# A change to a kernel

A Trainium2 kernel in raw Bass. Each change is traced through the code before it is run; then its result is given, and at the end why.

## The inputs

From the reference program:

~~~python
kernel_name = 'mk_xattn_ffn_d2_seqx_r4_86fa63'
~~~

The reference program's inputs, by name, type and shape:

~~~text
x: float32 [2, 1024, 256]
ctx_1024: float32 [2, 77, 256]
mask_Bx1x1xS2_ik0: int32 [2, 1, 1, 77]
L0_xattn_Wq: float32 [256, 256]
L0_xattn_bq: float32 [256]
L0_xattn_Wk: float32 [256, 256]
L0_xattn_bk: float32 [256]
L0_xattn_Wv: float32 [256, 256]
L0_xattn_bv: float32 [256]
L0_xattn_Wo: float32 [256, 256]
L0_xattn_bo: float32 [256]
L0_ffn_Wq: float32 [256, 1024]
L0_ffn_bq: float32 [1024]
L0_ffn_Wk: float32 [256, 1024]
L0_ffn_bk: float32 [1024]
L0_ffn_Wv: float32 [256, 1024]
L0_ffn_bv: float32 [1024]
L0_ffn_Wr: float32 [256, 16]
L0_ffn_br: float32 [16]
L0_ffn_Wo: float32 [256, 256]
L0_ffn_bo: float32 [256]
L1_ffn_w_router: float32 [256, 8]
L1_ffn_w1: float32 [8, 256, 1024]
L1_ffn_b1: float32 [8, 1024]
L1_ffn_w2: float32 [8, 1024, 256]
L1_ffn_b2: float32 [8, 256]
~~~

## The kernel

This version passes the check below. Parts that the changes do not touch are left out, as marked.

~~~python
from contextlib import ExitStack
import concourse.bass as bass
from concourse import mybir
ALU = mybir.AluOpType
ACT = mybir.ActivationFunctionType
AX = mybir.AxisListType
F32 = mybir.dt.float32
F32R = mybir.dt.float32r
BF16 = mybir.dt.bfloat16
I32 = mybir.dt.int32
U32 = mybir.dt.uint32
P = 128
B, S, D = 2, 1024, 256
KD = D // P
T = B * S // P
CH = 4
NC = T // CH
CW = CH * P
# ... lines 19 to 40 left out
class Link:
    def __init__(self, eng, sem):
        self.eng, self.sem, self.n, self.reg = eng, sem, 0, 0
    def __call__(self, ins, held=None):
# ... lines 45 to 47 left out
        if held is not None and not isinstance(self.reg, int):
# ... lines 49 to 58 left out
def cross_attention(nc, top, t, io):
    with ExitStack() as ctx:
        def sb(name, shape, dt=F32):
            return ctx.enter_context(nc.sbuf_tensor(name, shape, dt))
        def sem(name):
            return top.enter_context(nc.semaphore(name))
        NT = T // B
        W = B * P
# ... lines 67 to 69 left out
        x_all, ident = t["x_all"], t["ident"]
        xv = x_all[:].rearrange("p (b t) r -> p b t r", b=B)
        wk = sb("a_wk", [P, KD, KD, 2, P])
        wq, wv, wo = (sb(f"a_{n}", [P, KD, D]) for n in ("wq", "wv", "wo"))
# ... lines 74 to 98 left out
        psS = [ctx.enter_context(nc.psum_tensor(f"a_psS{m}", [P, 2, 512], F32)) for m in range(2)]
        psT = ctx.enter_context(nc.psum_tensor("a_psT", [P, 2, 512], F32))
        psX = ctx.enter_context(nc.psum_tensor("a_psX", [P, 2, W], F32))
        psQ = ctx.enter_context(nc.psum_tensor("a_psQ", [P, KD, W], F32))
# ... lines 103 to 124 left out
        def upto(eng, s, i, per, c):
            if not isinstance(i, int) or per * i + c > 0:
                eng.wait_ge(s, i * per + c)
        def reads(n):
            return min(n + 2, NT) + max(n - 2, 0) if isinstance(n, int) else n * 2
# ... lines 130 to 133 left out
        def _(sp):
# ... lines 135 to 164 left out
        def _(act):
# ... lines 166 to 169 left out
            act.dma_start(wq[:], io["xa_wq"]).then_inc(w_in, 16)
# ... lines 171 to 175 left out
            def copy_x(i, n):
                upto(act, xT_ps, i, 2, n + 1)
                act.copy(xnT[:], psX[:]).then_inc(x_read, 1)
            def query_high(i, n):
                upto(act, q_ps, i, 2, n + 1)
                upto(act, q_in, i, 2 * MOVES, MOVES * n)
                for m in range(KD):
                    ins = act.activation(qhi[:, m], psQ[:, m], ACT.Identity, bias=bq[:, m:m + 1], scale=1.0)
                ins.then_inc(q_hi, 1)
            def copy_h(i, n):
                upto(act, h_ps, i, 2, n + 1)
                act.copy(hT[:], psQ[:]).then_inc(h_sb, 1)
# ... lines 188 to 192 left out
            def normalise(i, n):
                upto(act, rstd_ready, i, 4, 2 * n + 2)
                upto(act, xT_ps, i, 2, n)
                for b in range(B):
                    xc = xv[:, b, 2 * i + n, 0:D] if isinstance(i, int) else \
# ... lines 198 to 220 left out
            def body(i):
                for g in range(2 * U):
                    c, u = divmod(g, U)
                    n = 2 * i + c if isinstance(i, int) else 2
                    if u == 0 and n >= 2:
                        copy_h(i, c - 2)
                    if not (isinstance(i, int) and 2 * U * i + g < LAG):
                        copy_p(i, g - LAG)
                    upto(act, sub_done, i, 2 * U, g + 1)
                    if u in BY_HEAD:
                        upto(act, pT_ps, i, 2 * U, g + 1 - U)
                        for head in range(HH):
                            a, j = divmod(head, GH)
                            ins = act.activation(pr[:, u, head * L:(head + 1) * L], psS[u % KD][:, a, j * L:(j + 1) * L],
# ... lines 235 to 254 left out
            token_tiles(0, 0, CH, lambda k: psS[0][:, k], 0)
            copy_p(end, -1)
            act.wait_ge(gx_ps, 2)
            token_tiles(1, 0, CH, lambda k: psS[1][:, k], 0)
            copy_h(end, -1)
            act.wait_ge(gx_ps, 3)
            for b in range(B):
                token_tiles(b, CH, NT - 1, lambda k: psS[k][:, b, 0:(NT - 1 - CH) * P], 1)
# ... lines 263 to 265 left out
        def _(pool):
# ... lines 267 to 291 left out
            link(pool.memset(ident[:], 0.0))
            pool.affine_select(out=ident[:], in_=ident[:], compare_op=ALU.not_equal, fill=1.0, base=0,
# ... lines 294 to 307 left out
            def body(i):
                for g in range(2 * U):
                    c, u = divmod(g, U)
                    n = 2 * i + c if isinstance(i, int) else 2
                    if u == 0:
                        upto(pool, xn_ready, i, 2, c + 1)
                        xc = xv[:, :, 2 * i + c, 0:D] if isinstance(i, int) else \
# ... lines 315 to 323 left out
                    if isinstance(i, int) and n == NT - 2:
                        (scale_queries, heads_constants, slot_constants, column_constants)[u]()
                    if isinstance(i, int) and n == NT - 1 and u == 1:
# ... lines 327 to 358 left out
            def column_constants():
# ... lines 360 to 362 left out
                pool.memset(t["g_warm"][:], 1.0)
# ... lines 364 to 377 left out
        def _(vec):
# ... lines 379 to 399 left out
            def query_low(i, n):
                upto(vec, q_hi, i, 2, n + 1)
                for m in range(KD):
                    ins = vec.scalar_tensor_tensor(qlo[:, m], psQ[:, m], bq[:, m:m + 1], qhi[:, m],
                                                   ALU.add, ALU.subtract)
                ins.then_inc(q_lo, 1)
            def add_output(i, n):
                upto(vec, o_ps, i, 2, n + 1)
                upto(vec, bo_added, i, 2, n + 1)
                xc = xv[:, :, 2 * i + n, 0:D] if isinstance(i, int) else \
                    xv[:, :, bass.ds(i * 2 + n, 1), 0:D].rearrange("p b a d -> p (b a) d")
                vec.tensor_tensor(xc, psX[:], xc, ALU.add).then_inc(x_read, 1)
# ... lines 412 to 428 left out
            for m in range(KD):
                for a in range(2):
                    ins = vec.scalar_tensor_tensor(kT[:, m, a], psS[m][:, a, 0:B * L].rearrange("p (b l) -> p b l", b=B),
# ... lines 432 to 463 left out
            def body(i):
                start = link.n
                if not isinstance(i, int):
                    link.reg = (i - 1) * per_pair
                for g in range(2 * U):
                    c, u = divmod(g, U)
                    n = 2 * i + c if isinstance(i, int) else 2
                    s4 = psS[u % KD][:, :, 0:GH * L].rearrange("p a (g l) -> p a g l", g=GH)
# ... lines 472 to 483 left out
                    if not (isinstance(i, int) and 2 * U * i + g == 0):
                        sums(i, g - 1)
                    if n == 0 and isinstance(i, int) and u < 3:
# ... lines 487 to 493 left out
                    if u == 3 and isinstance(i, int) and n == NT - 2:
# ... lines 495 to 541 left out
                ins = vec.bn_aggr(t["mv"][:, b * NT + NT - 1, :], final[:, b * NF, :])
            link(ins)
            vec.tensor_scalar(grstd[:, :, NT - 1:], gmv[:, :, NT - 1:, 1], EPS, None, ALU.add).then_inc(g_var, 1)
            vec.wait_ge(g_rstd, 3)
            gate_normalise([NT - 1, T - 1], 2 * CH - B)
            vec.wait_ge(gx_ps, 4)
            last = psT[:, 1, 0:KD * P].rearrange("p (k w) -> p k w", k=KD)
            vec.tensor_copy(xnT2[:, :, B * S - P:], last).then_inc(gx_dve, 1)
            link(vec.tensor_reduce(part[:, :, 1, 2], last, AX.X, ALU.add))
            vec.wait_ge(gx_sb, KD * (2 + B + 1))
            link(vec.tensor_reduce(mean[:], part[:, :, :, 0:3], AX.X, ALU.add))
            vec.tensor_scalar(mean16[:], mean[:].unsqueeze(3).to_broadcast([P, KD, B, H2]), 1.0 / S, None, ALU.mult)
        @block.tensor
        def _(pe):
            def transpose_x(i, n):
                upto(pe, xn_ready, i, 2, n + 1)
                for k in range(KD):
                    for b in range(B):
                        ins = pe.transpose(psX[:, k, b * P:(b + 1) * P], xn[:, b, k * P:(k + 1) * P], ident[:])
                ins.then_inc(xT_ps, 1)
            def query(i, n):
                for m in range(KD):
                    for k in range(KD):
                        ins = pe.matmul(psQ[:, m], wq[:, k, m * P:(m + 1) * P], xnT[:, k],
                                        start=(k == 0), stop=(k == KD - 1))
                ins.then_inc(q_ps, 1)
            def transpose_p(i, g):
                if isinstance(i, int) and i == g == 0:
                    pe.wait_ge(vblk_ready, U)
                upto(pe, pn_ready, i, 2 * U, g + 1)
                upto(pe, pT_sb, i, 2 * U, g)
                for c in range(VC):
                    ins = pe.transpose(wide(psT)[:, c * P:(c + 1) * P], pr[:, g % U, c * VR:(c + 1) * VR], ident[:])
                ins.then_inc(pT_ps, 1)
            def values(i, n, m):
                upto(pe, pT_sb, i, 2 * U, (n + 1) * U - (KD - 1 - m))
                for b in range(B):
                    for c in range(VC):
                        ins = pe.matmul(psQ[:, m, b * P:(b + 1) * P], vblk[:, b, m, c, :],
                                        pT[:, n % 2, m, c, b * P:(b + 1) * P], start=(c == 0), stop=(c == VC - 1))
                if m == KD - 1:
                    ins.then_inc(h_ps, 1)
            def output(i, n):
                for b in range(B):
                    for m in range(KD):
# ... lines 587 to 592 stand in the diff
                    for k in range(KD):
                        ins = pe.matmul(psS[m][:, a, 0:B * L].rearrange("p (b l) -> p b l", b=B), wk[:, k, m, a, :],
                                        ctxT[:, :, k, :], start=(k == 0), stop=(k == KD - 1))
            ins.then_inc(k_ps, 1)
            pe.wait_ge(ident_ready, 1)
            transpose_x(0, 0)
            pe.wait_ge(x_read, 1)
            pe.wait_ge(w_in, 32)
            query(0, 0)
            pe.wait_ge(v_in, 32)
            for b in range(B):
                for k in range(KD):
# ... lines 605 to 610 stand in the diff
                b, m = divmod(i, KD)
                if i:
                    pe.wait_ge(vblk_ready, i)
                for c in range(VC):
                    ins = pe.matmul(wide(psT)[:, c * P:(c + 1) * P],
                                    sel[:, c * VR:(c + 1) * VR], v_sb[:, b, m * P:(m + 1) * P], start=True, stop=True)
                ins.then_inc(vrep_ps, 1)
            repeat_values(0)
            transpose_x(0, 1)
            def body(i):
                for g in range(2 * U):
# ... lines 622 to 627 stand in the diff
                    if u == 0:
                        upto(pe, q_in, i, 2 * MOVES, MOVES * (c + 1))
                    upto(pe, exp_done if (g - 2) % U in BY_HEAD else sub_done, i, 2 * U, g - 1)
                    for a in range(2):
                        for part, q in ((kh, qs[c]), (kl, qf[c])):
                            ins = pe.matmul(psS[m][:, a, 0:GH * L], q[:, a, m, b * P:(b + 1) * P],
                                            part[:, m, a, b], start=(part is kh), stop=(part is kl))
                    ins.then_inc(s_ps, 1)
# ... lines 636 to 641 stand in the diff
                    if u == 0 and n + 1 < NT:
                        pe.wait_ge(x_read, reads(i * 2 + c))
                        upto(pe, h_sb, i, 2, c - 1)
                        query(i, c + 1)
                    if u == 1 and n >= 2:
                        pe.wait_ge(x_read, reads(i * 2 + c))
                        upto(pe, h_sb, i, 2, c - 1)
                        output(i, c - 2)
                    if u == 2 and n >= 1:
                        upto(pe, q_lo, i, 2, c + 2 if n + 1 < NT else c + 1)
                        upto(pe, h_sb, i, 2, c - 1)
                        values(i, c - 1, 0)
                    if u == 3 and n >= 1:
                        values(i, c - 1, 1)
                    if u == 3 and n + 2 < NT:
                        pe.wait_ge(x_read, reads(i * 2 + c) + (1 if n >= 2 else 0))
                        transpose_x(i, c + 2)
            iterations(pe, body)
            end = NT // 2
            transpose_p(end, -3)
            pe.wait_ge(x_read, reads(NT))
            pe.wait_ge(h_sb, NT - 1)
            output(end, -2)
            transpose_p(end, -2)
            def transpose_tile(ps, j):
                for k in range(KD):
                    ins = pe.transpose(ps(k), gxn[j][:, k * P:(k + 1) * P], ident[:])
                return ins
            pe.wait_ge(gx_ready, 1)
            for j in range(CH):
                ins = transpose_tile(lambda k: psS[0][:, k, j * P:(j + 1) * P], j)
            ins.then_inc(gx_ps, 1)
            values(end, -1, 0)
            transpose_p(end, -1)
            pe.wait_ge(gx_ready, 2)
            for j in range(CH):
                ins = transpose_tile(lambda k: psS[1][:, k, j * P:(j + 1) * P], CH + j)
            ins.then_inc(gx_ps, 1)
            values(end, -1, 1)
            pe.wait_ge(gx_ready, 3)
            pe.wait_ge(gx_sb, 2 * KD)
            late = NT - 1 - CH
            for j in range(B * late):
                ins = transpose_tile(lambda k: psS[k][:, j // late, j % late * P:(j % late + 1) * P], j)
            ins.then_inc(gx_ps, 1)
# ... lines 687 to 692 stand in the diff
                ins = transpose_tile(lambda k: psT[:, b, k * P:(k + 1) * P], 2 * CH - B + b)
            ins.then_inc(gx_ps, 1)
def choose_heads(nc, top, t, io):
    with ExitStack() as ctx:
        def sb(name, shape, dt=F32):
            return ctx.enter_context(nc.sbuf_tensor(name, shape, dt))
        def sem(name):
            return top.enter_context(nc.semaphore(name))
        ident, whead, bqk, bv = t["ident"], t["whead"], t["bqk"], t["bv"]
        fw, mean16, wr, br, bias_all = t["fw"], t["g_mean16"], t["g_wr"], t["g_br"], t["g_bias_all"]
        own_, under, below, code, ramp, off = (t["g_" + n] for n in ("own", "under", "below", "code", "ramp", "off"))
        NI, R = B * NA, B * H2
        head_col = sb("g_head_col", [1, NI], I32)
        dist, e, tmp, same, above = (sb(f"g_{n}", [R, H2]) for n in ("dist", "e", "tmp", "same", "above"))
        ntop, tot, mine, rank = (sb(f"g_{n}", [R, 1]) for n in ("ntop", "tot", "mine", "rank"))
        act8, pick = sb("g_act8", [R, NI]), sb("g_pick", [R, NI])
        biasT = sb("g_biasT", [R, 2, P])
        psG = ctx.enter_context(nc.psum_tensor("g_psG", [R, 512], F32))
        psE = ctx.enter_context(nc.psum_tensor("g_psE", [R, 512], F32))
        psC = ctx.enter_context(nc.psum_tensor("g_psC", [1, 512], F32))
        psB = ctx.enter_context(nc.psum_tensor("g_psB", [P, 2, 512], F32))
        psF = ctx.enter_context(nc.psum_tensor("g_psF", [P, 512], F32))
        names = ("dve", "logit", "shift", "exp", "act_s", "slot_ps", "pick_s", "col_ps", "col_s", "biasT_ps", "biasT_sb", "bsel_ps")
        (dve, logit_ps, shifted, exp_done, act_ready, slot_ps, pick_ready, col_ps, col_ready, biasT_ps, biasT_sb,
         bsel_ps) = (sem("g_" + n) for n in names)
        block = ctx.enter_context(nc.Block())
        def copy_head(eng, copy, i):
            r = eng.value_load(head_col[0:1, i:i + 1], min_val=0, max_val=H2 - 1)
            copy(whead[:, i], fw[:, :, bass.ds(r, 1), :].rearrange("p k a c -> p k (a c)"))
        @block.scalar
        def _(act):
            act.wait_ge(biasT_ps, 1)
            act.copy(biasT[:, 0], psB[0:R, 0, 0:P])
            act.copy(biasT[:, 1, 0:HD2], psB[0:R, 1, 0:HD2]).then_inc(biasT_sb, 1)
            act.wait_ge(shifted, 1)
            act.activation(e[:], dist[:], ACT.Exp, bias=ntop[:], scale=1.0, accum_out=tot[:]).then_inc(exp_done, 1)
            act.wait_ge(col_ready, 1)
            for i in range(1, NI - 2, 2):
                copy_head(act, act.copy, i)
        @block.gpsimd
        def _(pool):
            pool.wait_ge(col_ready, 1)
            for i in range(NI - 2, NI):
                copy_head(pool, pool.tensor_copy, i)
        @block.vector
        def _(vec):
            link = Link(vec, dve)
            vec.wait_ge(logit_ps, 1)
            link(vec.tensor_tensor(dist[:], psG[:, 0:H2], br[:], ALU.add))
            vec.tensor_reduce(ntop[:], dist[:], AX.X, ALU.max, negate=True).then_inc(shifted, 1)
            vec.wait_ge(exp_done, 1)
            link(vec.reciprocal(tot[:], tot[:]))
            link(vec.tensor_scalar(dist[:], e[:], tot[:], None, ALU.mult))
            link(vec.tensor_tensor(tmp[:], dist[:], own_[:], ALU.mult))
            link(vec.tensor_reduce(mine[:], tmp[:], AX.X, ALU.add))
            link(vec.scalar_tensor_tensor(same[:], dist[:], mine[:], under[:], ALU.is_equal, ALU.mult))
            link(vec.scalar_tensor_tensor(above[:], dist[:], mine[:], same[:], ALU.is_gt, ALU.add))
            link(vec.tensor_reduce(rank[:], above[:], AX.X, ALU.add))
            vec.tensor_scalar(act8[:], rank[:].to_broadcast([R, NI]), NA - 0.5, None, ALU.is_lt).then_inc(act_ready, 1)
            vec.wait_ge(slot_ps, 1)
            vec.wait_ge(act_ready, 1)
            vec.scalar_tensor_tensor(pick[:], psE[:, 0:NI], 0.0, act8[:], ALU.is_equal, ALU.mult).then_inc(pick_ready, 1)
            vec.wait_ge(col_ps, 1)
            vec.tensor_tensor(head_col[:], psC[:, 0:NI], off[:], ALU.add).then_inc(col_ready, 1)
            vec.wait_ge(col_ready, 1)
            for i in range(0, NI - 2, 2):
                copy_head(vec, vec.tensor_copy, i)
            vec.wait_ge(bsel_ps, 1)
            vec.tensor_copy(bqk[:], psB[:, 0, 0:NI])
# ... lines 762 to 767 stand in the diff
            ins.then_inc(logit_ps, 1)
# ... lines 769 to 774 stand in the diff
            pe.wait_ge(pick_ready, 1)
            pe.matmul(psC[:, 0:NI], ramp[:, NI:NI + 1], pick[:], start=True, stop=True).then_inc(col_ps, 1)
# ... lines 777 to 784 stand in the diff
            return ctx.enter_context(nc.sbuf_tensor(name, shape, dt))
        def sem(name):
            return top.enter_context(nc.semaphore(name))
        x_all, ident, xnT = t["x_all"], t["ident"], t["xnT"]
        whead, bqk, bv = t["whead"], t["bqk"], t["bv"]
        NI = B * NA
        v_all, bo = sb("h_v_all", [P, NI, S // P, HD2]), sb("h_bo", [P, D])
        NQ = S // P
        KT = S // P
        HK = KT // 2
        QP = 2
        PER = NQ // QP
        NU = NI * NQ
        NG = NU // QP
        LAG = 3
        MOVES = 6 * 16
        hi = [sb(f"h_hi{i}", [P, CW], F32R) for i in range(2)]
        lo = [sb(f"h_lo{i}", [P, CW], F32R) for i in range(2)]
        qs = [sb(f"h_qs{i}", [P, S], F32R) for i in range(2)]
        kh = [sb(f"h_kh{i}", [P, S], F32R) for i in range(2)]
        kl = [sb(f"h_kl{i}", [P, S], F32R) for i in range(2)]
        vs = [sb(f"h_vs{i}", [P, KT, 2, HD2], F32R) for i in range(2)]
        pr = sb("h_p", [P, 4, S])
        nmx, sm, rs = sb("h_nmx", [P, NU]), sb("h_sm", [P, NU]), sb("h_rs", [P, NU])
        pTh = [sb(f"h_pTh{i}", [P, KT, QP * P], F32R) for i in range(2)]
        pTl = [sb(f"h_pTl{i}", [P, KT, QP * P], F32R) for i in range(2)]
        oT = t["oT"]
        olo = sb("h_olo", [HD2, 2, QP * P])
        psS = [ctx.enter_context(nc.psum_tensor(f"h_psS{m}", [P, S], F32)) for m in range(2)]
        psT = [ctx.enter_context(nc.psum_tensor(f"h_psT{m}", [P, HK, P], F32)) for m in range(2)]
        psP = ctx.enter_context(nc.psum_tensor("h_psP", [P, 512], F32))
        psO = ctx.enter_context(nc.psum_tensor("h_psO", [P, 512], F32))
        names = ("bo_in", "qk_ps", "qk_hi", "qk_lo", "vh_ready",
                 "v_ready", "s_ps", "max_ready", "exp_done", "rs_ready", "pn_ready", "pT_ps", "pT_hi", "pT_lo",
                 "o_ps", "o_sb", "v_ps", "v_sb", "olo_s")
        (bo_in, qk_ps, qk_hi, qk_lo, vh_ready, v_ready, s_ps, max_ready,
         exp_done, rs_ready, pn_ready, pT_ps, pT_hi, pT_lo, o_ps, o_sb, v_ps, v_sb,
         olo_ready) = (sem("h_" + n) for n in names)
        bo_added = t["bo_added"]
        qk_in = [sem(f"h_qk_in{c}") for c in range(2)]
        vbank = [b[:, 0:2].rearrange("p a (s d) -> p (a s) d", d=HD2) for b in psT] + \
            [psO[:, 0:NA * HD2].rearrange("p (s d) -> p s d", d=HD2)]
        early = [range(KT + 3 * u - (u > 0), min(KT + 3 * u + 2, 2 * KT)) for u in range(LAG)]
        def upto(eng, s, count):
            if count > 0:
                eng.wait_ge(s, count)
        def place(eng, p, part):
            i, ch = divmod(p, 2)
            cols, low_half, high_half = slice(ch * CW, (ch + 1) * CW), slice(0, HD2), slice(HD2, P)
# ... lines 834 to 839 left out
        def _(sp):
# ... lines 841 to 851 left out
        def _(pool):
# ... lines 853 to 868 left out
        def _(act):
            def project(p, ps=psP):
# ... lines 871 to 896 left out
            for u in range(NU):
# ... lines 898 to 902 left out
                act.activation(pr[:, u % 4], psS[u % 2][:], ACT.Exp, bias=nmx[:, u:u + 1], scale=1.0,
# ... lines 904 to 924 left out
        def _(vec):
            def project(p, ps=psP):
# ... lines 927 to 950 left out
            for u in range(NU):
                i, q = divmod(u, NQ)
                vec.wait_ge(s_ps, u + 1)
                vec.tensor_reduce(nmx[:, u:u + 1], psS[u % 2][:], AX.X, ALU.max, negate=True).then_inc(max_ready, 1)
# ... lines 955 to 972 left out
        def _(pe):
            def project(p, piece, ps=psP):
                i, ch = divmod(p, 2)
                hf, k = divmod(piece, KD)
                if piece == 0 and ps is psP:
                    upto(pe, qk_lo, p)
                cols, at = slice(hf * CW // 2, (hf + 1) * CW // 2), i // NA * S + ch * CW
# ... lines 980 to 983 left out
            def transposes(u):
                for hf in range(2):
                    pe.wait_ge(pn_ready, u + 1)
                    upto(pe, pT_lo, 2 * u + hf - 1)
                    for k in range(HK):
                        ins = pe.transpose(psT[hf][:, k], pr[:, u % 4, (hf * HK + k) * P:(hf * HK + k + 1) * P], ident[:])
# ... lines 990 to 1002 left out
            for p, ps in ((0, psP), (1, psO)):
# ... lines 1004 to 1006 left out
                b, i = divmod(j, KT)
                upto(pe, v_sb, j - 2)
                if j == 2:
                    pe.wait_ge(qk_lo, 2)
                for k in range(KD):
                    ins = pe.matmul(vbank[j % 3],
                                    xnT[:, k, b * S + i * P:b * S + (i + 1) * P],
                                    whead[:, b * NA:(b + 1) * NA, k, 2 * HD2:3 * HD2],
                                    start=(k == 0), stop=(k == KD - 1))
                ins.then_inc(v_ps, 1)
            for j in range(KT):
                project_v(j)
            for u in range(NU):
                i, q = divmod(u, NQ)
                if q == 0:
                    for c in range(2):
                        pe.wait_ge(qk_in[c], MOVES * (i + 1))
                upto(pe, exp_done, u - 1)
                for hf in range(2):
                    for part in (kh, kl):
                        ins = pe.matmul(psS[u % 2][:, hf * CW:(hf + 1) * CW], qs[i % 2][:, q * P:(q + 1) * P],
                                        part[i % 2][:, hf * CW:(hf + 1) * CW], start=(part is kh), stop=(part is kl))
                ins.then_inc(s_ps, 1)
                if u == 0:
                    for piece in range(2 * KD):
                        project(2, piece)
                if u < LAG:
                    for j in early[u]:
                        project_v(j)
                if u == LAG:
                    pe.wait_ge(v_sb, 2 * KT)
                ahead = 2 * i + 3 + q // 4
                if ahead >= 2 * NI:
                    ahead = None
                if ahead:
                    for piece in ((), (), (0, 1), (2, 3))[q % 4]:
                        project(ahead, piece)
                if u >= LAG:
                    transposes(u - LAG)
                if u >= 5:
                    values((u - 5) // 2, (u - 5) % 2)
            transposes(NU - 3)
            values(NG - 3, 1)
            transposes(NU - 2)
            values(NG - 2, 0)
            transposes(NU - 1)
# ... lines 1053 to 1058 stand in the diff
            return ctx.enter_context(nc.sbuf_tensor(name, shape, dt))
        def sem(name):
            return top.enter_context(nc.semaphore(name))
        x_all, ident, table = t["x_all"], t["ident"], t["table"]
        both, ctxs, wr = sb("c_both", [P, B, KD, RW]), sb("c_ctx", [L, B, D]), t["wr"]
        ctxT = both[:, :, :, 0:L]
        ctx_in = sem("c_ctx_in")
        stats = sb("c_stats", [P, 2, CH, 6])
        mv, rstd, oT, wo = t["mv"], t["rstd"], t["oT"], t["wo"]
        mhalf = sb("c_mhalf", [P, CH])
        mv4, rstd4, shift4 = x_all[:, :, D:D + 2], x_all[:, :, D + 1], x_all[:, :, D + 2]
        flat = t["xg"][:].rearrange("p g r -> p (g r)")
        xn = flat[:, 0:2 * CH * D].rearrange("p (s j d) -> p s j d", s=2, j=CH)
        xnT = flat[:, 2 * CH * D:2 * (CH * D + KD * CW)].rearrange("p (s k q) -> p s k q", s=2, k=KD)
        sq = sb("c_sq", [L, 2, CW])
        inner = sb("c_inner", [RW, 2, CW])
        spare = flat[:, 2 * (2 * CH * D):]
        e, first, rank, logit = (spare[:, i * T * NE:(i + 1) * T * NE].rearrange("p (t e) -> p t e", e=NE) for i in range(4))
        oh = sb("c_oh", [P, T + 1, NE], BF16)
        best, tot, low, wgt = (sb(f"c_{n}", [P, T]) for n in ("best", "tot", "low", "wgt"))
        before, ones = sb("c_before", [P, P], BF16), sb("c_ones", [P, P], BF16)
        numi, num = sb("c_numi", [P, P], I32), sb("c_num", [P, P])
        steps, raised = sb("c_steps", [P, NE, T]), sb("c_raised", [P, TG])
        toki, tok1 = sb("c_toki", [P, T], I32), sb("c_tok1", [P, T])
        lower = sb("c_lower", [P, NE, NE])
        fits, shares = sb("c_fits", [P, NE, T]), sb("c_shares", [P, NE, NE])
        tiles, first_slot, ends = (sb(f"c_{n}", [P, NE]) for n in ("tiles", "first_slot", "ends"))
        slotf, group, place = (sb(f"c_{n}", [P, T]) for n in ("slotf", "group", "place"))
        passed = spare[:, 4 * T * NE:4 * T * NE + T * TG].rearrange("p (t g) -> p t g", g=TG)
        here = sb("c_here", [P, T, P], F32R)
        sent, shared = sb("c_sent", [P, T, TG], F32R), sb("c_shared", [P, T, 2, TG], F32R)
        whole, rest = sb("c_whole", [P, T], F32R), sb("c_rest", [P, T])
        empty = sb("c_empty", [P, TG])
        tabf = sb("c_tabf", [1, TABLE])
        done_e = spare[0:1, 4 * T * NE + T * TG:4 * T * NE + (T + NE) * TG].rearrange("p (g e) -> p g e", e=NE)
        stored = sem("c_stored")
        t["landed"], t["ready"] = [sem(f"c_landed{i}") for i in range(NG)], sem("c_ready")
        src, dst, share = t["src"], t["dst"], t["share"]
        psX = ctx.enter_context(nc.psum_tensor("c_psX", [P, KD, CW], F32))
        psH = [ctx.enter_context(nc.psum_tensor(f"c_psH{i}", [RW, CW], F32)) for i in range(2)]
        psO = ctx.enter_context(nc.psum_tensor("c_psO", [P, CH, D], F32))
        psR_bank = ctx.enter_context(nc.psum_tensor("c_psR", [P, 512], F32))
        products = psR_bank[:, 0:2 * T * NE].rearrange("p (t x e) -> p t x e", x=2, e=NE)
        psM, psR = products[:, :, 0], products[:, :, 1]
        psC = ctx.enter_context(nc.psum_tensor("c_psC", [P, 512], F32))
# ... lines 1104 to 1118 left out
        def _(sp):
# ... lines 1120 to 1133 left out
        def _(pool):
# ... lines 1135 to 1170 left out
        def _(act):
            def copy_x(n):
# ... lines 1173 to 1175 left out
                act.copy(xnT[:, n % 2], psX[:]).then_inc(xT_sb, 1)
# ... lines 1177 to 1206 left out
        def _(vec):
# ... lines 1208 to 1247 left out
            vec.tensor_copy(mix[RA:, :, 1], ident[RA:RW, RA:RW].unsqueeze(1).to_broadcast([NE, B, NE]))
# ... lines 1249 to 1357 left out
        def _(pe):
# ... lines 1359 to 1369 left out
            def transpose(n):
# ... lines 1371 to 1373 left out
                for k in range(KD):
                    for j in range(CH):
                        ins = pe.transpose(psX[:, k, j * P:(j + 1) * P], xn[:, n % 2, j, k * P:(k + 1) * P], ident[:])
# ... lines 1377 to 1387 left out
                if n >= 1:
                    pe.wait_ge(x_done, n)
                for j in range(CH):
                    ins = pe.matmul(psO[:, j], inner[0:L, n % 2, j * P:(j + 1) * P], ctxs[:, n // (NC // B)],
                                    start=True, stop=True)
                ins.then_inc(o_ps, 1)
            def route_update(n):
                pe.wait_ge(g_ready, n + 1)
                if n == 0:
                    pe.wait_ge(y_sb, T // 2 - 1)
                for j in range(CH):
                    ins = pe.matmul(products[:, n * CH + j], inner[:, n % 2, j * P:(j + 1) * P], mix[:, n // (NC // B)],
                                    start=True, stop=True)
                ins.then_inc(r_ps, 1)
            pe.wait_ge(consts, 1)
            for k in range(KD):
                ins = pe.matmul(column, full_ones[:], wr[:, k], start=(k == 0), stop=(k == KD - 1))
            ins.then_inc(count_ps, 1)
            pe.wait_ge(t["wo_in"], 16)
            attended(0)
            pe.wait_ge(oh_ready, 1)
            for r in range(1, 5):
                attended(r)
            pe.wait_ge(ctx_in, 48)
            for b in range(B):
                for k in range(KD):
                    ins = pe.matmul(mix_in[:, b], ctxT[:, b, k, :], wrc[:, b, k], start=(k == 0), stop=(k == KD - 1))
            ins.then_inc(count_ps, 1)
            transpose(0)
            attended(5)
            hidden(0)
            attended(6)
            transpose(1)
            attended(7)
            hidden(1)
            pe.wait_ge(oh_ready, 2)
            route_update(0)
            output(0)
            transpose(2)
            hidden(2)
            route_update(1)
            output(1)
            transpose(3)
            hidden(3)
            route_update(2)
# ... lines 1433 to 1438 stand in the diff
            for i in range(T):
# ... lines 1440 to 1458 stand in the diff
            return ctx.enter_context(nc.sbuf_tensor(name, shape, dt))
        def sem(name):
            return top.enter_context(nc.semaphore(name))
        ident, table, xg, w2h, w2l = (t[n] for n in ("ident", "table", "xg", "w2h", "w2l"))
        t["w1h2"], t["w1l2"] = sb("w1h2", [P, KD * FF], F32R), sb("w1l2", [P, KD * FF], F32R)
        bias, dst, share, ready = (t[n] for n in ("bias", "dst", "share", "ready"))
        xn = t["oT"][:, 0:D]
        xh, xl = sb("e_xh", [P, KD, P], F32R), sb("e_xl", [P, KD, P], F32R)
        h = t["oT"][:, D:D + FF].rearrange("p (a f) -> p a f", a=2)
        hh, hl = sb("e_hh", [P, FB, P], F32R), sb("e_hl", [P, FB, P], F32R)
        psX = ctx.enter_context(nc.psum_tensor("e_psX", [P, KD, P], F32))
        psH = [ctx.enter_context(nc.psum_tensor(f"e_psH{i}", [P, 512], F32)) for i in range(2)]
        psT = [ctx.enter_context(nc.psum_tensor(f"e_psT{i}", [P, FB // 2, P], F32)) for i in range(2)]
        psY = ctx.enter_context(nc.psum_tensor("e_psY", [P, 512], F32))
        names = ("xn_s", "xT_ps", "xh_s", "xl_s", "h_ps", "h_sb", "hT_ps", "hh_s", "hl_s",
                 "y_ps", "y_s", "y_done", "out_s", "bias_free")
        (xn_ready, xT_ps, xh_ready, xl_ready, h_ps, h_sb, hT_ps, hh_ready, hl_ready, y_ps, y_sb,
         y_done, out_done, bias_free) = (sem("e_" + n) for n in names)
        in3, low1, low2 = (t[n] for n in ("in3", "low1", "low2"))
        block = ctx.enter_context(nc.Block())
        def upto(eng, s, n, per, c):
            if not isinstance(n, int):
                eng.wait_ge(s, n * per + c)
            elif per * n + c > 0:
                eng.wait_ge(s, per * n + c)
        def load(eng, at, top_value, least=0):
            return eng.value_load(table[0:1, bass.ds(at, 1)], min_val=least, max_val=top_value)
        def tiles(eng, change, body):
            ends = []
            def bounds(n):
                for e in range(len(ends), len(ends) + n):
                    ends.append(load(eng, ENDS + e, MT - (NE - 1 - e), e + 2))
            change(0, bounds)
            body(0, 0, bounds)
            with eng.Fori(1, ends[0]) as g:
                body(g, 0)
            for e in range(1, NE):
                change(e)
                with eng.Fori(ends[e - 1], ends[e]) as g:
                    body(g, e)
        @block.sync
        def _(sp):
            for e in range(2, NE):
                if e + 1 < NE:
                    sp.wait_ge(low1, 2 * e)
# ... lines 1504 to 1513 left out
        def _(pool):
# ... lines 1515 to 1547 left out
        def _(act):
# ... lines 1549 to 1554 left out
            def x_high(g):
                upto(act, xT_ps, g, 1, 1)
                upto(act, h_ps, g, 2, 0)
                act.copy(xh[:], psX[:]).then_inc(xh_ready, 1)
# ... lines 1559 to 1587 left out
        def _(vec):
            def x_low(g):
                upto(vec, xh_ready, g, 1, 1)
                vec.tensor_tensor(xl[:], psX[:], xh[:], ALU.subtract).then_inc(xl_ready, 1)
            def finish(g):
# ... lines 1593 to 1595 left out
                vec.tensor_tensor(psY[:, 0:D], psY[:, 0:D], bias[:, bass.ds((e % NB) * (FF + D) + FF, D)],
                                  ALU.add).then_inc(y_sb, 1)
                upto(vec, y_sb, g, 1, 1)
                vec.scalar_tensor_tensor(row[:, 0:D], psY[:, 0:D], share[:, bass.ds(g, 1)], row[:, 0:D], ALU.mult,
# ... lines 1600 to 1613 left out
            def body(g, e, bounds=None):
# ... lines 1615 to 1618 left out
                    vec.tensor_tensor(h[:, hf], psH[hf][:], bias[:, at:at + 512], ALU.add).then_inc(h_sb, 1)
                x_low(g + 1)
                if bounds:
                    bounds(2)
                if not isinstance(g, int):
                    finish(g - 1)
                for hf in range(2):
                    upto(vec, hh_ready, g, 2, hf + 1)
                    part = slice(hf * FB // 2, (hf + 1) * FB // 2)
                    vec.scalar_tensor_tensor(hl[:, part], psT[hf][:], 0.0, hh[:, part], ALU.max,
                                             ALU.subtract).then_inc(hl_ready, 1)
                if bounds:
                    bounds(4)
            tiles(vec, change, body)
            finish(load(vec, LAST, MT - 1, NE))
        @block.tensor
        def _(pe):
            second_at = pe.alloc_register("e_second_at")
            def transpose_x(g):
                upto(pe, xn_ready, g, 1, 1)
                upto(pe, xl_ready, g, 1, 0)
                for k in range(KD):
                    ins = pe.transpose(psX[:, k], xn[:, k * P:(k + 1) * P], ident[:])
                ins.then_inc(xT_ps, 1)
            def hidden(g, e):
                upto(pe, xl_ready, g, 1, 1)
                for hf in range(2):
                    upto(pe, h_sb, g, 2, 0)
                    for k in range(KD):
                        for n, (x_, w_) in enumerate(((xh, "w1h"), (xl, "w1h"), (xh, "w1l"))):
                            ins = pe.matmul(psH[hf][:], x_[:, k], halves(t[w_ + str(e % 3)][:])[:, k, hf],
                                            start=(k == 0 and n == 0), stop=(k == KD - 1 and n == 2))
                    ins.then_inc(h_ps, 1)
            def transpose_h(g):
                for hf in range(2):
                    upto(pe, h_sb, g, 2, hf + 1)
                    upto(pe, hl_ready, g, 2, 0)
                    for k in range(FB // 2):
                        ins = pe.transpose(psT[hf][:, k], h[:, hf, k * P:(k + 1) * P], ident[:])
                    ins.then_inc(hT_ps, 1)
            def output(g, at):
                upto(pe, hl_ready, g, 2, 2)
                for k in range(FB):
                    for n, (h_, w_) in enumerate(((hh, w2h), (hl, w2h), (hh, w2l))):
                        ins = pe.matmul(psY[:, 0:D], h_[:, k],
# ... lines 1664 to 1673 stand in the diff
                hidden(g, e)
                transpose_x(g + 1)
                if bounds:
                    bounds(3)
                if not isinstance(g, int):
                    output(g - 1, nc.s_assert_within(pe.snap(second_at), 0, FB * D))
                pe.reg_mov(second_at, e % 2 * FB * D)
                if bounds:
                    bounds(2)
                pe.wait_ge(low2, 2 * (e + 1))
                transpose_h(g)
            tiles(pe, change, body)
            output(load(pe, LAST, MT - 1, NE), (NE - 1) % 2 * FB * D)
def halves(w):
    return w.rearrange("p (k h f) -> p k h f", k=KD, h=2)
def half_second(x):
    return slice(x * FB * D // 2, (x + 1) * FB * D // 2)
def staged(t, e, x):
    return t["wst"][:, e % 2, KD * FF + x * FB * D // 2:KD * FF + (x + 1) * FB * D // 2]
def high_first(act, t, e, hf):
    act.wait_ge(t["in1"][e % 2], 16 * (e // 2 + 1))
    act.copy(halves(t[f"w1h{e % 3}"][:])[:, :, hf], halves(t["wst"][:, e % 2, 0:KD * FF])[:, :, hf]).then_inc(t["high1"], 1)
def low_first(pool, t, e, hf):
    pool.wait_ge(t["high1"], 2 * e + hf + 1)
    pool.tensor_tensor(halves(t[f"w1l{e % 3}"][:])[:, :, hf], halves(t["wst"][:, e % 2, 0:KD * FF])[:, :, hf],
                       halves(t[f"w1h{e % 3}"][:])[:, :, hf], ALU.subtract).then_inc(t["low1"], 1)
def high_second(act, t, e, x):
    act.wait_ge(t["in2"][e % 2], 16 * (e // 2 + 1))
    act.copy(t["w2h"][:, e % 2, half_second(x)], staged(t, e, x)).then_inc(t["high2"], 1)
def low_second(vec, t, e, x):
    vec.wait_ge(t["high2"], 2 * e + x + 1)
    vec.tensor_tensor(t["w2l"][:, e % 2, half_second(x)], staged(t, e, x), t["w2h"][:, e % 2, half_second(x)],
                      ALU.subtract).then_inc(t["low2"], 1)
def gather(pool, t, g):
    pool.indirect_dma_start(out=t["xg"][:, g, :], out_offset=None, in_=t["rows"],
                            in_offset=bass.IndirectOffsetOnAxis(ap=t["src"][:, g:g + 1].bitcast(U32), axis=0),
                            bounds_check=B * S - 1, oob_is_err=False).then_inc(t["landed"][g % NG], 16)
def arrived(pool, t, g):
    pool.wait_ge(t["landed"][g % NG], 16 * (g // NG + 1))
    pool.sem_inc(t["ready"], 1)
def fetch_first(sp, t, io, e):
    arrived = t["in1"][e % 2]
    sp.dma_start(t["wst"][:, e % 2, 0:KD * FF], io["m_w1"][e]).then_inc(arrived, 16)
def fetch_bias(sp, t, io, e):
    sp.dma_start(t["bias"][:, e % NB * (FF + D):(e % NB + 1) * (FF + D)], io["m_b"][e]).then_inc(t["in3"][e % NB], 16)
def fetch_second(sp, t, io, e):
    sp.dma_start(t["wst"][:, e % 2, KD * FF:WE], io["m_w2"][e]).then_inc(t["in2"][e % 2], 16)
def program(nc, io):
    with ExitStack() as top:
        def sb(name, shape, dt=F32):
            return top.enter_context(nc.sbuf_tensor(name, shape, dt))
        t = {"x_all": sb("x_all", [P, T, ROW]), "ident": sb("ident", [P, P])}
# ... lines 1726 to 1731 left out
        for name in ("c_in", "high1", "low1", "high2", "low2"):
            t[name] = top.enter_context(nc.semaphore(name))
        for name in ("in1", "in2"):
            t[name] = [top.enter_context(nc.semaphore(f"{name}_{i}")) for i in range(2)]
# ... lines 1736 to 1738 left out
        with ExitStack() as attention:
# ... lines 1740 to 1742 left out
            with ExitStack() as choice:
                R = B * H2
                for name, shape, dt in (("fw", [P, KD, H2, 3 * HD2], F32), ("g_mean16", [P, KD, B, H2], F32),
# ... lines 1746 to 1749 left out
                                        ("g_off", [1, B * NA], F32), ("g_warm", [P, 512], BF16)):
# ... lines 1751 to 1754 left out
        for name, shape, dt in (("wst", [P, 2, WE], F32), ("w1h0", [P, KD * FF], F32R), ("w1l0", [P, KD * FF], F32R),
# ... lines 1756 to 1802 left out
~~~

## The check

Each version is built for the chip and then run in the instruction-level simulator with its race detector on. The run must end, and the outputs must be finite and agree with the reference within bounds. A version can fail by a data race, a semaphore race, a deadlock, NaN or inf, wrong values, a read of memory that it has not written, or a refusal by the build. The simulator fills memory that was never written with NaN and refuses most reads of bytes that still belong to an earlier tile. The race detector takes semaphore waits and drains, with what follows from them, as order. Queue order serves between TensorE's matmuls and transposes, except in the row-tile case below; on another engine it does not order a compute instruction's write after an earlier compute instruction's read, whatever the distance. It also counts as data races, when nothing orders them, two engines on one PSUM bank and 32-partition quadrant, reads included; two matmuls from different row tiles of one tiling mode into one bank and quadrant; and two Pool instructions in which different Q7 cores both read or both write the same 16 partitions, the cores being counted from each operand's start partition. A wait on an engine's compute instruction covers its earlier compute instructions. Most reads of SBUF or PSUM bytes last written under another tensor's name are refused, padding included.

## Change 1, to the kernel above

~~~diff
--- before.py
+++ after.py
@@ -587,6 +587,9 @@
                         ins = pe.matmul(psX[:, b], hT[:, m, b * P:(b + 1) * P], wo[:, m, :],
                                         start=(m == 0), stop=(m == KD - 1))
                 ins.then_inc(o_ps, 1)
+            def unread(n):
+                for _ in range(n):
+                    pe.matmul(psS[0][:, 0, 512 - P:], wq[:, 0, 0:P], wq[:, 0, 0:P], start=True, stop=True)
             pe.wait_ge(c_in, 32)
             for m in range(KD):
                 for a in range(2):
@@ -605,6 +608,7 @@
                     ins = pe.matmul(psT[0:L, 0, b * D:(b + 1) * D], ctxT[:, b, k, :], wv[:, k, :],
                                     start=(k == 0), stop=(k == KD - 1))
             ins.then_inc(v_ps, 1)
+            unread(5)
             pe.wait_ge(consts, 1)
             pe.wait_ge(v_ready, 1)
             def repeat_values(i):
@@ -622,6 +626,10 @@
                     c, u = divmod(g, U)
                     b, m = divmod(u, KD)
                     n = 2 * i + c if isinstance(i, int) else 2
+                    if n == 0 and isinstance(i, int) and u == 0:
+                        unread(6)
+                    if n == 0 and isinstance(i, int) and u == 2:
+                        unread(3)
                     if n == 0 and isinstance(i, int) and u < 2:
                         pe.wait_ge(kh_ready, u + 1)
                         pe.wait_ge(kl_ready, 2 * (u + 1))
@@ -636,6 +644,8 @@
                     if not (isinstance(i, int) and 2 * U * i + g < LAG):
                         transpose_p(i, g - LAG)
                     if n == 0 and isinstance(i, int) and u < 3:
+                        if u == 1:
+                            unread(3)
                         repeat_values(u + 1)
                     if n == 1 and isinstance(i, int) and u == 0:
                         pe.wait_ge(x_rest, 64)
@@ -687,6 +697,7 @@
             pe.wait_ge(h_sb, NT)
             pe.wait_ge(x_read, reads(NT) + 1)
             output(end, -1)
+            unread(10)
             pe.wait_ge(gx_ready, 4)
             pe.wait_ge(pT_sb, U * NT)
             for b in range(B):
@@ -762,6 +773,10 @@
             vec.tensor_copy(bv[0:HD2], psB[0:HD2, 1, 0:NI])
         @block.tensor
         def _(pe):
+            def unread(n):
+                for _ in range(n):
+                    pe.matmul(psF[:], t["g_warm"][:, 0:P], t["g_warm"][:], start=True, stop=True)
+            unread(3)
             for k in range(KD):
                 ins = pe.matmul(psG[:, 0:H2], mean16[:, k].rearrange("p b h -> p (b h)"), wr[:, k, :],
                                 start=(k == 0), stop=(k == KD - 1))
@@ -769,6 +784,7 @@
             pe.transpose(psB[0:R, 0, 0:P], bias_all[:, 0], ident[:])
             pe.transpose(psB[0:R, 1, 0:HD2], bias_all[0:HD2, 1], ident[0:HD2, 0:HD2]).then_inc(biasT_ps, 1)
             pe.matmul(psE[:, 0:NI], ident[0:R, 0:R], code[:].rearrange("p b s -> p (b s)"), start=True, stop=False)
+            unread(8)
             pe.wait_ge(act_ready, 1)
             pe.matmul(psE[:, 0:NI], below[:].rearrange("p b h -> p (b h)"), act8[:], start=False,
                       stop=True).then_inc(slot_ps, 1)
@@ -777,8 +793,7 @@
             pe.wait_ge(biasT_sb, 1)
             pe.matmul(psB[:, 0, 0:NI], biasT[:, 0], pick[:], start=True, stop=True)
             pe.matmul(psB[0:HD2, 1, 0:NI], biasT[:, 1, 0:HD2], pick[:], start=True, stop=True).then_inc(bsel_ps, 1)
-            for _ in range(7):
-                pe.matmul(psF[:], t["g_warm"][:, 0:P], t["g_warm"][:], start=True, stop=True)
+            unread(9)
 def gated_attention(nc, top, t, io):
     with ExitStack() as ctx:
         def sb(name, shape, dt=F32):
@@ -1053,6 +1068,8 @@
             values(NG - 2, 1)
             values(NG - 1, 0)
             values(NG - 1, 1)
+            for _ in range(4):
+                pe.matmul(psP[:, 0:P], ident[:], ident[:], start=True, stop=True)
 def context_mlp(nc, top, t, io):
     with ExitStack() as ctx:
         def sb(name, shape, dt=F32):
@@ -1433,6 +1450,11 @@
             output(2)
             route_update(3)
             output(3)
+            def unread(n):
+                for _ in range(n):
+                    pe.matmul(psX[:, 0], t["w1h0"][:, 0:P], t["w1h0"][:, 0:CW], start=True, stop=True)
+            pe.wait_ge(t["high1"], 1)
+            unread(8)
             pe.wait_ge(consts, 2)
             pe.wait_ge(oh_ready, 3)
             pe.matmul(counts, before[:], oh[:], start=True, stop=False)
@@ -1440,19 +1462,19 @@
                 ins = pe.matmul(counts[:, i + 1:], ones[:], oh[:, i].unsqueeze(1).to_broadcast([P, T - i, NE]),
                                 start=False, stop=(i == T - 1))
             ins.then_inc(count_ps, 1)
-            pe.wait_ge(t["high1"], 1)
-            for _ in range(18):
-                pe.matmul(psX[:, 0], t["w1h0"][:, 0:P], t["w1h0"][:, 0:CW], start=True, stop=True)
+            unread(24)
             pe.wait_ge(sent_ready, 1)
             for i in range(T):
                 if i % CH == 0:
                     pe.wait_ge(here_ready, i // CH + 1)
                 ins = pe.matmul(inverse, here[:, i], sent[:, i], start=(i == 0), stop=(i == T - 1))
             ins.then_inc(inv_ps, 1)
+            unread(7)
             pe.wait_ge(sent_ready, 2)
             for i in range(T):
                 ins = pe.matmul(shares_in, here[:, i], shared[:, i], start=(i == 0), stop=(i == T - 1))
             ins.then_inc(inv_ps, 1)
+            unread(10)
 def experts(nc, top, t, io):
     with ExitStack() as ctx:
         def sb(name, shape, dt=F32):
@@ -1664,10 +1686,15 @@
                                         w_[:].rearrange("p a w -> p (a w)")[:, bass.ds(at + k * D, D)],
                                         start=(k == 0 and n == 0), stop=(k == FB - 1 and n == 2))
                 ins.then_inc(y_ps, 1)
+            def unread(n):
+                for _ in range(n):
+                    pe.matmul(psY[:], t["w1h0"][:, 0:P], t["w1h0"][:, 0:512], start=True, stop=True)
             def change(e, bounds=None):
                 if e == 0:
+                    unread(3)
                     bounds(1)
                     transpose_x(0)
+                    unread(5)
                     bounds(2)
                 pe.wait_ge(low1, 2 * (e + 1))
             def body(g, e, bounds=None):
~~~

### Trace

1. Hunks in order. Every added instruction is a TensorE matmul with `start=True, stop=True` and no increment.
- 587: `unread` in cross_attention writes `psS[0][:, 0, 384:512]`, half 0 of a two-bank tensor, and reads `wq[:, 0, 0:128]` twice.
- 605: `unread(5)` after the `v_ps` increment.
- 622: `unread(6)` at i=0, g=0, and `unread(3)` at g=2, before the score matmuls.
- 636: `unread(3)` at g=1, after the score matmuls.
- 687: `unread(10)` after `output(end, -1)`.
- 762, 769, 777: choose_heads, 3, 8 and 9 matmuls into `psF` from `g_warm`.
- 1053: four matmuls into `psP[:, 0:128]` from `ident`.
- 1433, 1440: context_mlp, 8, 24, 7 and 10 matmuls into `psX[:, 0]`; the `high1` wait moves earlier.
- 1664: experts, 3 and 5 matmuls into `psY` from `w1h0`.

2. Rule for all hunks. The Trainium skill, "PSUM — Partial Sum Buffer", states that two engines on one bank and quadrant collide even on disjoint columns, and that a first matmul clears written-bits, not data, over the bank. Each `unread` therefore needs the bank's other-engine accesses ordered before it and after it. All outputs are [128, ≤512] fp32, one bank, with 128 contraction rows, so they are legal and share a row tile.

3. Source `wq`. TensorE has `pe.wait_ge(w_in, 32)` and `query(0, 0)`, which reads `wq`, ahead of the first `unread`. The operand is written by then.

4. `unread(5)`. The earlier user of psS[0] half 0 is the key projection, `psS[m][:, a, 0:B * L]`, signalled by `k_ps`. VectorE reads it in the `kT[:, m, a]` loop (lines 429 to 431), m=0, a=0 being the same bank. Which waits has TensorE passed at this point? `c_in`, `ident_ready`, `xn_ready` ≥ 1, `x_read` ≥ 1, `w_in`, `v_in`. `reads(0) = min(2, 8) + 0 = 2`; the first two `x_read` increments come from ScalarE's `copy_x`, since `add_output` needs `o_ps`. So `x_read` ≥ 1 covers ScalarE up to `copy_x(0, 0)` and what ScalarE waited on, `xT_ps` included.

5. Do `xn_ready` ≥ 1 and `x_read` ≥ 1 carry VectorE past the `kT` loop? That would follow if VectorE's work for tile 0 came after the `kT` loop in its program. The lines around the loop (412 to 428, 432 to 463) are left out. TensorE increments `k_ps` before `transpose_x(0, 0)`, so either order is free of deadlock. No printed line between `k_ps` and `unread(5)` waits on a semaphore that the `kT` loop is shown to raise; the waits `v_ready`, `kh_ready` and `kl_ready` all come after it. On the printed lines the five writes into bank psS[0] half 0 are unordered with the VectorE read of that bank.

6. `unread(6)` at g=0 follows `v_ready` ≥ 1 and `xn_ready` ≥ 2 (`transpose_x(0, 1)`), but precedes `kh_ready` ≥ 1. The incrementer of `v_ready` is left out. If it is VectorE after the `kT` loop, this call is ordered; the call of step 5 still sits before that wait.

7. `unread(3)` at g=1. At g=0, u=0, m=0, TensorE writes `psS[0][:, a, 0:GH * L]` and raises `s_ps` to 1. VectorE takes `s4 = psS[u % KD]`, psS[0] for g=0, and TensorE's own guard for reuse is `upto(pe, exp_done if (g - 2) % U in BY_HEAD else sub_done, i, 2 * U, g - 1)`. With i=0 the count is g−1: −1 at g=0, 0 at g=1, and `upto` emits nothing unless the count is positive. At g=2 it is 1, and that wait shows that the readers of g=0 are finished with psS[0].

8. Between `s_ps` = 1 and the `unread(3)` at g=1, TensorE passes these waits: at g=0 `repeat_values(1)` with `vblk_ready` ≥ 1, `x_read` ≥ 2, no `h_sb` wait (count −1); at g=1 `kh_ready` ≥ 2 and `kl_ready` ≥ 4. `transpose_p(i, g - LAG)` is skipped when 1 < LAG. ScalarE has `copy_p(end, -1)` in its tail and TensorE has `transpose_p(end, -3)`, `-2`, `-1`, so LAG is 3 and it is skipped. `x_read` ≥ 2 is `copy_x(0, 1)`, which `query(0, 1)` needs at g=0. VectorE's block `if n == 0 and isinstance(i, int) and u < 3:` comes after its `s4` work and has a hidden body (487 to 493). TensorE's wait in `repeat_values(u + 1)` for `vblk_ready` ≥ 2 comes after the `unread`, not before it.

9. Could `vblk_ready` ≥ 1 or `kl_ready` ≥ 4 cover VectorE's g=0 read? TensorE runs `repeat_values(u + 1)` for u = 0, 1, 2 with waits 1, 2, 3, and `transpose_p` waits for `vblk_ready` ≥ U = 4, so four increments exist; VectorE's block runs three trips. If those trips give increments 2, 3, 4, the first precedes the loop and covers nothing of g=0. If the block instead raises `kl_ready` at u=0, VectorE's reads are covered. The lines are left out. ScalarE's read remains when 0 is in `BY_HEAD`: `act.activation(pr[:, u, ...], psS[u % KD][:, a, ...])` after `sub_done` ≥ 1, guarded only by `exp_done` at g=2. `BY_HEAD` is left out too. No printed wait closes this call.

10. `unread(3)` at g=2 stands at the top of the trip, before the wait of count g−1 = 1 from step 7. New waits since step 8: `vblk_ready` ≥ 2 only (`output` needs n ≥ 2). That may cover VectorE's g=0 trip; it is not shown to cover a ScalarE exponential on psS[0]. The write goes ahead of the printed wait of step 7 that frees the bank.

11. Data and bits. Columns 384 to 511 overlap scores only if GH·L > 384; L is left out. Each score group restarts with `start=(part is kh)` and no `unread` splits a group, so cleared bits do no harm.

12. `unread(10)`. TensorE wrote `psS[k][:, j // late, ...]`, late = 8−1−4 = 3, columns 0 to 383, raising `gx_ps` to 3. ScalarE reads them after `act.wait_ge(gx_ps, 3)` in `token_tiles(b, CH, NT - 1, lambda k: psS[k][:, b, 0:384], 1)`; b=0, k=0 is the bank of `unread`. TensorE then waits `h_sb` ≥ 8, raised by `copy_h(end, -1)`, which ScalarE issues before `act.wait_ge(gx_ps, 3)`. It waits `x_read` ≥ `reads(8)`+1 = 8+6+1 = 15: eight `copy_x` and seven `add_output`, the seventh being `add_output(end, -2)`, dependent on `o_ps` 7, raised before any `gx_ps`. `gx_sb` ≥ 2·KD = 4 was waited before `gx_ps` 3 and covers only the first two `token_tiles`. After the writes, nothing ScalarE waits on follows `unread(10)` before its read. Both the read and the ten writes follow `gx_ps` = 3, and no printed semaphore orders them: TensorE write against ScalarE read on one bank.

13. choose_heads. `psF` has no reader and is its own bank, so `unread(8)` inside the open `psE` group leaves psE's bits alone. `g_warm` is set by Pool in the previous block. Closed.

14. gated_attention. The readers of `psP` are the `project` steps, early in the loop relative to the last `values`, whose waits are left out.

15. context_mlp. `psX` was last read by `copy_x(3)`; `hidden(3)` consumes `xnT` from it before `unread(8)`, with its wait left out. The `high1` wait needs ScalarE's `high_first` not to depend on `count_ps` 3; its position is hidden. `w1h0[:, 0:512]` is k=0, half 0, written under `high1` ≥ 1.

16. experts. `psY` is first read in `finish`, after `y_ps`, raised by a later matmul on TensorE. `output` restarts its group. Closed.

17. Weighing. The race detector accepts only waits as order, so step 12 is expected to be flagged on any schedule, and steps 5, 9 and 10 offer earlier bank conflicts on psS[0] that hidden lines may or may not close. All are of one kind. The possible deadlock of step 15 would come later. The forecast is a PSUM bank conflict on psS[0] half 0.

Verdict before the run: it fails with a data race (chance of passing: 7 in 100).

### Result

The version failed with a data race.

~~~text
PsumBankConflict: PSUM bank conflict (core 0): PE WRITE(a_psS0) and the earlier DVE READ(a_psS0) both use PSUM bank 0, partitions 0-31, and nothing orders them: the earlier instruction is DVE instruction #21 and engine PE is only synchronized with DVE instructions through #14.
Prior Instruction I-780 : DVE TensorScalarPtr wait:S[a_k_ps]>=1 out=[dt.float32@a_kT_set:[[616, 128], [1, 154]]] in=[dt.float32@a_psS0_set:[[1024, 128], [1, 154]], dt.float32@a_bk_set:[[4, 128], [1, 1]], dt.float32@a_keep4_set:[[154, 128], [1, 154]]] op0=AluOpType.add reverse0=False op1=AluOpType.mult reverse1=False apply_transpose=False is_tensor_scalar_addr=False is_scalar_tensor_tensor=True is_tensor_tensor_scan=False negate_second_output=False 
Current Instruction I-1331 :  PE Matmult out=[dt.float32@a_psS0_set+384:[[1024, 128], [1, 128]]] in=[dt.float32@a_wq_set:[[512, 128], [1, 128]], dt.float32@a_wq_set:[[512, 128], [1, 128]]] start_tensor_calc=True stop_tensor_calc=True tile_size=(128, 128) tile_position=(0, 0) 
~~~

## Trying a fix

Step 5 found it: PE I-1331, synchronised through DVE #14, writes a_psS0 unordered with DVE #21 (I-780). Steps 6 to 12 leave the later calls equally open. All eight banks being used, a repair needs, per call, one whose readers TensorE already awaited: psX early, psQ last.

~~~diff
--- before.py
+++ after.py
@@ -588,7 +588,7 @@
                                         start=(m == 0), stop=(m == KD - 1))
                 ins.then_inc(o_ps, 1)
-            def unread(n):
+            def unread(n, to=psX):
                 for _ in range(n):
-                    pe.matmul(psS[0][:, 0, 512 - P:], wq[:, 0, 0:P], wq[:, 0, 0:P], start=True, stop=True)
+                    pe.matmul(to[:, 0, 0:P], wq[:, 0, 0:P], wq[:, 0, 0:P], start=True, stop=True)
             pe.wait_ge(c_in, 32)
             for m in range(KD):
@@ -621,4 +621,5 @@
                 ins.then_inc(vrep_ps, 1)
             repeat_values(0)
+            unread(6)
             transpose_x(0, 1)
             def body(i):
@@ -627,6 +628,4 @@
                     b, m = divmod(u, KD)
                     n = 2 * i + c if isinstance(i, int) else 2
-                    if n == 0 and isinstance(i, int) and u == 0:
-                        unread(6)
                     if n == 0 and isinstance(i, int) and u == 2:
                         unread(3)
@@ -698,5 +697,5 @@
             pe.wait_ge(x_read, reads(NT) + 1)
             output(end, -1)
-            unread(10)
+            unread(10, psQ)
             pe.wait_ge(gx_ready, 4)
             pe.wait_ge(pT_sb, U * NT)
~~~

The first eleven writes follow `x_read` ≥ 1 and precede `transpose_x(0, 1)`; the six at g=1 and g=2 follow `x_read` ≥ 2 and precede `transpose_x(0, 2)`. The last ten follow `h_sb` ≥ 8, past the final read of psQ. Each live group restarts on TensorE. The risk left is in hidden lines: the place of `inverse` in context_mlp and the `high1` wait that moved earlier. A pass is likely. Chance of passing: 83 in 100.

The patched version passed the check.

The run confirms that the patched kernel passes, though not on a chip, and that `inverse` and the earlier `high1` wait did no harm there. The patch cures the fault without adding a wait and gives up only the place of `unread(6)`, now ahead of `transpose_x(0, 1)`. "Steps 6 to 12 leave the later calls equally open" overstates: step 6 leaves its call conditional and step 11 concerns data. "A repair needs" is too strict: an added wait for the readers of `psS[0]` ahead of a call could order it as well. No run tested the later calls' moves alone.

## Why change 1 failed

The rule is from the Trainium skill, "PSUM — Partial Sum Buffer": two engines on one bank and quadrant collide even on disjoint columns. Before the change, TensorE's next matmuls into the bank of `psS[0][:, 0]` after the key projection were the g=0 scores, which follow `kh_ready` ≥ 1 and `kl_ready` ≥ 2.

On a chip, overlap in time would raise `PSUM_COLLISION` and could corrupt `kT`; whether the two overlap was not run.

The trace in hindsight. Step 5 decided it, naming the reported pair; step 17 ranked it below step 12, as a conflict that hidden lines might close. Its "only waits" is too narrow: the detector also takes drains and, between TensorE's matmuls and transposes except in the row-tile case, queue order; that changes nothing here. The message settles step 5's doubt: TensorE's waits do not cover the `kT` read.

The possible conflicts of steps 9, 10 and 12 were not put to a run: the first run stopped ahead of those calls, and the patched version takes them all off psS[0]. It keeps the code of steps 13 to 16 and passed, so step 15's deadlock did not occur.

Steps 5, 6, 9, 10, 12, 14 and 15, among others, rested on left-out lines; LAG = 3 in step 8 was inferred.

To carry over. When a filler matmul is added into a PSUM tensor, list every ScalarE or VectorE access to that bank in the quadrants that it writes. Find the waits or drains, and what follows from them, by which the latest one of each engine ahead of the filler has finished before it starts, and each following one starts after it has finished. Disjoint columns within a bank and quadrant do not separate the engines.
